# A change to a kernel

A Trainium2 kernel in raw Bass. Each change is traced through the code before it is run; then its result is given, and at the end why.

## The inputs

The reference program's inputs, by name, type and shape:

~~~text
x: float32 [8, 100, 512]
ctx_1024: float32 [8, 722, 512]
L0_attn_Wi: float32 [512, 512]
L0_attn_bi: float32 [512]
L0_attn_Wg: float32 [512, 512]
L0_attn_bg: float32 [512]
L0_attn_Wo: float32 [512, 512]
L0_attn_bo: float32 [512]
L0_xattn_gamma_media: float32 [512]
L0_xattn_beta_media: float32 [512]
L0_xattn_gamma_lat: float32 [512]
L0_xattn_beta_lat: float32 [512]
L0_xattn_Wq: float32 [512, 1024]
L0_xattn_bq: float32 [1024]
L0_xattn_Wkv: float32 [512, 2048]
L0_xattn_bkv: float32 [2048]
L0_xattn_Wo: float32 [1024, 512]
L0_xattn_bo: float32 [512]
L0_ffn_Wr: float32 [512, 8]
L0_ffn_br: float32 [8]
L0_ffn_W1: float32 [8, 512, 2048]
L0_ffn_W2: float32 [8, 2048, 512]
~~~

## The kernel

This version passes the check below. Parts that the changes do not touch are left out, as marked.

~~~python
from contextlib import ExitStack
import numpy as np
import concourse.bass as bass
from concourse import mybir
from concourse.alu_op_type import AluOpType as ALU
F32 = mybir.dt.float32
F32R = mybir.dt.float32r
I32 = mybir.dt.int32
ACT = mybir.ActivationFunctionType
AX = mybir.AxisListType.X
B, T, D = 8, 100, 512
MEDIA = 722
HEADS, DH = 8, 128
INNER = HEADS * DH
FFN, E = 2048, 8
P = 128
ND = D // P
NTOK = B * T
EPS = 1e-5
HALF = 4
HT = HALF * T
MC = -(-MEDIA // P)
KC = MC + 1
# ... lines 24 to 28 left out
DUP = P // 2
assert 0 < LAT0 < T and KLAST <= DUP
SH = [412, KEYS - 412]
ROWS = HEADS * T
RT = -(-ROWS // P)
RLAST = ROWS - (RT - 1) * P
GROUPS = [[0, 1], [2, 3], [4, 5, 6]]
GW = 2 * P + RLAST
TILE = 128
# ... lines 38 to 44 stand in the diff
NREC = 2 + E
def rows_of(tile):
    return RLAST if tile == RT - 1 else P
# ... lines 48 to 58 left out
        self.eng, self.sem, self.n, self.turn, self.per = eng, sem, 0, None, 0
    def add(self, ins):
        ins.then_inc(self.sem, 1)
        self.n += 1
        return ins
    def join(self):
        v = self.n if self.turn is None else self.turn * self.per + self.n
        self.eng.wait_ge(self.sem, v)
    def enter(self, turn, per):
        self.turn, self.per, self.start = turn, per, self.n
# ... lines 69 to 73 left out
        self.n, self.turn = self.start, None
class Ring:
    def __init__(self, banks, read, begin):
        self.banks, self.read, self.begin, self.n, self.turn, self.per = banks, read, begin, 0, 0, 0
    def at(self, turn, per, first):
        assert per % 2 == 0
        self.turn, self.per, self.n = turn, per, first
# ... lines 81 to 91 left out
class Memory:
    def __init__(self, nc):
        self.nc = nc
        self.at = -(-nc.sbuf_base // 64) * 64
        self.end = nc.sbuf_usable_end
        self.placed = []
    def __call__(self, name, shape, dtype=F32):
        size = int(np.prod(shape[1:])) * 4
        t = self.nc.alloc_sbuf_tensor_at(name, shape, dtype, offset=self.at)
        self.placed.append((t, self.at))
# ... lines 102 to 109 stand in the diff
    ctx = ExitStack()
    def sem(name):
        return ctx.enter_context(nc.semaphore(name))
    bank = [ctx.enter_context(nc.psum_tensor(f"bank{k}", [P, 512], F32)) for k in range(8)]
    def dram(name, shape, dtype=F32):
# ... lines 115 to 121 stand in the diff
    phalf = mem("phalf", [P, 16])
    gm = mem("gm", [P, D])
    bm = mem("bm", [P, D])
    bv = mem("bv", [P, HEADS])
    bk = mem("bk", [P, HEADS])
# ... lines 127 to 140 left out
    iota = mem("iota", [P, P])
# ... lines 142 to 151 stand in the diff
    xt_l = mem("xt_l", [P, ND, KEYS + 2], F32R)
    qt_h = mem("qt_h", [P, ND, ROWS + RLAST], F32R)
    qt_l = mem("qt_l", [P, ND, ROWS - RLAST], F32R)
    pr = [mem(f"pr{k}", [P, KPAD]) for k in range(3)]
# ... lines 156 to 162 stand in the diff
    x3b = mem("x3b", [P, D])
    x3t = mem("x3t", [P, ND, T])
    cqn = mem("cqn", [P, RT])
# ... lines 166 to 170 left out
    smx = mem("smx", [P, 6])
# ... lines 172 to 183 stand in the diff
    hs_l = mem.over(hs, "hs_l", [P, ND, NTOK], F32R)
    boa = mem.over(hs_h, "boa", [P, D])
# ... lines 186 to 214 stand in the diff
        wsl.append(mem(f"wsl{k}", [P, 4, FC], F32R))
    after = mem.at
    mem.at = raw_at
# ... lines 218 to 222 left out
    mem.at = after
# ... lines 224 to 248 left out
    s_x = [sem(f"s_xin{b}") for b in range(B)]
    s_w3 = [sem(f"s_w3_{k}") for k in range(3)]
    s_id, s_wk = sem("s_id"), sem("s_wk")
    s_wil = sem("s_wil")
    s_ca, s_wq, s_wb, s_cc, s_zout = sem("s_ca"), sem("s_wq"), sem("s_wb"), sem("s_cc"), sem("s_zout")
# ... lines 254 to 260 stand in the diff
    s_qout = [sem("s_qout0"), sem("s_qout1")]
    s_apart = sem("s_apart")
    s_rawz, s_lat = sem("s_rawz"), sem("s_lat")
    s_cp, s_ce, s_cout = sem("s_cp"), sem("s_ce"), sem("s_cout")
    s_raw, s_rawfree, s_mvr, s_rsr, s_apr, s_ln = (sem(n) for n in (
        "s_raw", "s_rawfree", "s_mvr", "s_rsr", "s_apr", "s_ln"))
    s_qb, s_qbfree, s_x1l, s_x1free, s_x2, s_x2out, s_cq, s_cqfree = (sem(n) for n in (
# ... lines 268 to 275 stand in the diff
        "s_lm", "s_gate", "s_oh", "s_rk", "s_ohv", "s_tp", "s_idx", "s_ctl"))
    s_w = [sem(f"s_w{k}") for k in range(4)]
    s_wh, s_wl, s_vused = sem("s_wh"), sem("s_wl"), sem("s_vused")
    s_gat, s_gfree, s_x3g, s_xtp, s_xth, s_xtl = (sem(n) for n in (
        "s_gat", "s_gfree", "s_x3g", "s_xtp", "s_xth", "s_xtl"))
    s_hp, s_gelu, s_htp, s_hth, s_htl, s_yp, s_yo, s_out, s_yofree = (sem(n) for n in (
# ... lines 282 to 293 stand in the diff
    for what, k in plan:
        if what in ("T+", "Q+", "S+", "N+", "PT+"):
# ... lines 296 to 306 stand in the diff
        return Ring(tbank, s_tread, 0), Ring(zbank, s_zread, 1)
    def batches(eng, body, chain=None, per=0):
        with eng.Fori(0, B - 1) as b:
# ... lines 310 to 316 left out
        for what, k in events:
# ... lines 318 to 325 left out
    norms = [("A", 0), ("A", 1), ("B", 0), ("B", 1), ("C", 0), ("C", 1)] + [("H", b) for b in range(HALF)]
    norms += [("A", 2), ("A", 3), ("B", 2), ("B", 3), ("C", 2), ("C", 3)]
# ... lines 328 to 333 stand in the diff
    pieces = [(1, 0), (1, 1), (1, 2), (2, 0), (1, 3), (2, 1), (2, 2), (2, 3)]
    piece_of = {p: n for n, p in enumerate(pieces)}
    NW = len(pieces)
    last_expert = E - 1
    def slots(eng, body, chain=None, per=0):
        eng.wait_ge(s_ctl, 1)
# ... lines 340 to 345 left out
        def expert(e):
            at = (lambda r: ctl[0:1, r, e:e + 1]) if isinstance(e, int) else (lambda r: ctl[0:1, r, bass.ds(e, 1)])
# ... lines 348 to 363 left out
    def split_products(pe, dest, pairs, start, stop):
        n = len(pairs)
        for k, ((lh, ll), (rh, rl)) in enumerate(pairs):
            pe.matmul(dest, lh, rh, start=start and k == 0, stop=False)
            pe.matmul(dest, lh, rl, start=False, stop=False)
            last = pe.matmul(dest, ll, rh, start=False, stop=stop and k == n - 1)
        return last
    with ctx:
        block = ctx.enter_context(nc.Block())
# ... lines 373 to 379 stand in the diff
                             allow_slow_non_contiguous=True).then_inc(s_cq, 16)
                sp.dma_start(cqn[0:RLAST, RT - 1:RT], d_c[b, m:ROWS].rearrange("(p o) -> p o", o=1)).then_inc(s_cq, 16)
            for b in range(B):
# ... lines 383 to 389 stand in the diff
            for k, name in enumerate(("WiT", "WgT", "WoT")):
                sp.dma_start(w3[k][:], a[name].rearrange("(c p) n -> p c n", p=P)).then_inc(s_w3[k], 16)
# ... lines 392 to 394 left out
            def load_latents(b):
                sp.dma_start(raw[MLAST:P, MC - 1, :], d_ln[b, 0:LAT0, :]).then_inc(s_lat, 16)
# ... lines 397 to 405 left out
            loads_c = [(desc[:], a["desc"]), (eid[:], a["eid"]), (tokv[0:T, :], a["tokv"]),
                       (before[:], a["before"]), (ones[:], a["ones"]), (ones8[:], a["ones"][:, 0:E]),
                       (inner[:], a["inner"]), (sizes[:], a["sizes"]),
                       (iota[:], a["iota"]), (brb[:], bc(a["br"], E)), (bv[:], a["bv"]),
                       (wr[:], a["Wr"].rearrange("(c p) e -> p c e", p=P))]
# ... lines 411 to 442 stand in the diff
            sp.dma_start(d_tok[NTOK:NTOK + 1, :], x2b[0:1, :]).then_inc(s_zout, 16)
            sp.dma_start(x1b[0:T, :], d_x1[0]).then_inc(s_x1l, 16)
            sp.wait_ge(s_zout, 16)
            sp.sem_inc(s_x2out, 16)
            def batch(b, events):
                more = ("T+", 0) in events
                if more:
                    sp.wait_ge(s_rawfree, b + 1)
                    load_context(b + 1, b + 1)
                    load_latents(b + 1)
                    sp.wait_ge(s_qbfree, b + 1)
                    load_queries(b + 1)
                    sp.wait_ge(s_cqfree, b + 1)
                    load_bias_rows(b + 1)
                else:
                    sp.wait_ge(s_qbfree, B)
                    load_weights(0, 0, range(2))
                    sp.wait_ge(s_vused, 1)
                    load_weights(0, 0, range(2, 4))
                sp.wait_ge(s_x2, b + 1)
                sp.dma_start(d_tok[bass.ds(b * T, T), :], x2b[0:T, :]).then_inc(s_x2out, 16)
                if more:
                    sp.dma_start(x1b[0:T, :], d_x1[b + 1]).then_inc(s_x1l, 16)
# ... lines 466 to 477 left out
        def _(pool):
# ... lines 479 to 509 left out
            for b in range(B):
                pool.wait_ge(s_xha, b + 1)
                pool.tensor_tensor(xin[0:T, b, :], xin[0:T, b, :], boa[0:T, :], ALU.add).then_inc(s_xr, 1)
# ... lines 513 to 516 left out
            norm_rows(0)
# ... lines 518 to 526 stand in the diff
                ch.add(pool.tensor_scalar(rsx[0:T, 1:2], rsx[0:T, 0:1], EPS, 0.0, ALU.add, ALU.add))
# ... lines 528 to 530 left out
                pool.sem_inc(s_rsx, 1)
            def run(b, events):
                for what, k in events:
                    if what == "R" and k == 0:
                        router_std(b)
                    elif what == "X":
                        pool.wait_ge(s_xnh, b * KC + k + 1)
                        if k < KC - 1:
                            pool.tensor_tensor(xn_l[:, k, :], raw[:, k, :], xn_h[:, k, :].bitcast(F32), ALU.subtract
                                               ).then_inc(s_xnl, 1)
                        else:
                            part = (slice(DUP, P), k, slice(None))
                            pool.wait_ge(s_xnl, b * KC + k)
                            pool.tensor_tensor(xn_l[part], raw[part], xn_l[part].bitcast(F32), ALU.subtract
                                               ).then_inc(s_xnl, 1)
# ... lines 546 to 552 stand in the diff
            batches(pool, lambda b, events: steps(run, b, events), ch, POOL_B)
            router_std(B)
            pool.wait_ge(s_idx, 1)
            pool.wait_ge(s_x2out, 16 * (B + 1))
            pool.sem_inc(s_yofree, 1)
# ... lines 558 to 582 left out
        def _(pe):
# ... lines 584 to 606 left out
            for b, chunks in ([(0, [0, 1, 2]), (1, [0, 1, 2]), (0, [3]), (1, [3])]
# ... lines 608 to 613 left out
                cols = slice(b * T, (b + 1) * T)
# ... lines 615 to 620 left out
            def latents(half):
                for bb in range(HALF):
                    b = half * HALF + bb
                    pe.wait_ge(s_lnr, b + 1)
                    if b >= 2:
                        pe.wait_ge(s_tel, b - 1)
                    for c in range(ND):
                        last = pe.transpose(tbank[b % 2][:, c * T:(c + 1) * T], xh[0:T, b, c * P:(c + 1) * P],
# ... lines 629 to 660 stand in the diff
            def apart():
                pe.sem_inc(s_apart, 1)
            def run(b, events):
                for what, k in events:
                    if what == "T":
# ... lines 666 to 669 left out
                        t, _, _ = tb.take()
                        r = tcols(k)[1]
                        if r < P:
                            apart()
# ... lines 674 to 696 stand in the diff
                        for half in range(2):
                            cols = slice(at, at + SH[half])
# ... lines 699 to 712 left out
                    elif what == "PT":
                        pe.wait_ge(s_p, b * RT + k + 1)
                        r = rows_of(k)
                        for chunks in (range(0, 4), range(4, KC)):
                            tb.free(pe)
                            t, _, _ = tb.take()
# ... lines 719 to 830 left out
        def _(act):
# ... lines 832 to 843 left out
            for e in range(ND):
                if e >= 2:
                    act.wait_ge(s_hsc, e - 1)
                for w, dst in enumerate((ug, gg)):
                    for half in range(2):
                        act.wait_ge(s_ugp, n + 1)
                        act.activation(dst[e % 2][:, half * HT:(half + 1) * HT], bank[n % 4][:, 0:HT],
                                       (ACT.Identity, ACT.Sigmoid)[w], bias=ab[:, w, e:e + 1]).then_inc(s_ugs, 1)
# ... lines 852 to 854 left out
                    act.wait_ge(s_xr, B)
# ... lines 856 to 885 stand in the diff
            def run(b, events):
                for what, k in events:
                    if what == "T":
                        t, _, n = tb.take()
                        act.wait_ge(s_tb, n)
                        c0, w = tcols(k)
                        act.copy(xt_h[:, :, c0:c0 + w], t[:].rearrange("p (c n) -> p c n", c=ND)[:, :, 0:w]
                                 ).then_inc(s_hi, 1)
                    elif what == "X":
                        if k < KC - 1:
                            act.copy(xn_h[:, k, :], raw[:, k, :]).then_inc(s_xnh, 1)
                        else:
# ... lines 898 to 906 stand in the diff
                            act.copy(sl[half][0:RLAST, 0:SH[half]], s_pair[k % 2][half][RLAST:2 * RLAST, 0:SH[half]]
                                     ).then_inc(s_slc, 1)
                    elif what in "SE":
                        if k == 0:
                            act.wait_ge(s_padp, 1)
                        act.wait_ge(s_nb, b * RT + k + 1)
# ... lines 913 to 923 left out
                    elif what == "PT":
# ... lines 925 to 927 left out
                        for chunks in (range(0, 4), range(4, KC)):
                            t, _, u = tb.take()
# ... lines 930 to 983 left out
        def _(dve):
            ch = Chain(dve, s_dve)
            def stats(st, mv, src):
                ch.add(dve.bn_stats(st, src))
                ch.join()
                return ch.add(dve.bn_aggr(mv, st))
# ... lines 990 to 1000 stand in the diff
                    r = MLAST if c == MC - 1 else P
                    ch.add(dve.bn_aggr(mvr[0:r, c, :], str_[0:r, c, :]))
                tally(s_mvr)
            def rows_norm(turn):
                dve.wait_ge(s_rsr, turn + 1)
                for c in range(MC):
                    r = MLAST if c == MC - 1 else P
                    dve.tensor_scalar(raw[0:r, c, :], raw[0:r, c, :], mvr[0:r, c, 0:1], rsr[0:r, c:c + 1],
                                      ALU.subtract, ALU.mult).then_inc(s_apr, 1)
            def low(dst, src, high):
                return dve.tensor_tensor(dst, src, high.bitcast(F32), ALU.subtract)
# ... lines 1012 to 1014 left out
            def low_rows(b, n, src, done):
                dve.wait_ge(s_tha, n + 1)
                part = (slice(None), slice(None), slice(b * T, (b + 1) * T))
# ... lines 1018 to 1029 left out
            for b in range(B):
                dve.tensor_scalar(xh[0:T, b, :], xin[0:T, b, :], mva[0:T, 0, b, 0:1], rsa[0:T, 0, b:b + 1],
                                  ALU.subtract, ALU.mult).then_inc(s_xha, 1)
            for b in range(B):
# ... lines 1034 to 1041 stand in the diff
                ch.add(dve.tensor_scalar(og[:], g[:], -1.0, 1.0, ALU.mult, ALU.add))
                ch.join()
                ch.add(dve.tensor_tensor(u[:], u[:], og[:], ALU.mult))
                ch.add(dve.memset(g[:].rearrange("p (b t) -> p b t", b=B)[:, :, 0:1], 0.0))
                ch.join()
# ... lines 1047 to 1054 stand in the diff
                    for b in bs:
                        dve.wait_ge(s_op, b + 1)
# ... lines 1057 to 1059 left out
                        dve.sem_inc(s_x1, 1)
# ... lines 1061 to 1077 left out
                elif what == "C":
# ... lines 1079 to 1083 left out
                    for b in bs:
# ... lines 1085 to 1092 stand in the diff
            tb, zb = rings()
            hi = [0, 0]
            def high_part():
                hi[0] += 1
                dve.wait_ge(s_hi, hi[1] * HI_USES + hi[0])
# ... lines 1098 to 1100 left out
            def run(b, events):
                for what, k in events:
                    if what == "T":
                        t, read, _ = tb.take()
                        high_part()
                        c0, w = tcols(k)
# ... lines 1107 to 1123 stand in the diff
                            tally(s_cqfree)
                    elif what == "S":
                        s0, s1 = s_pair[k % 2]
                        m = rows_of(k)
                        if k < RT - 1:
                            dve.wait_ge(s_s, b * RT + k + 1)
                        else:
                            for half in range(2):
                                dve.wait_ge(s_slc, b * 2 + half + 1)
                                part = (slice(0, RLAST), slice(0, SH[half]))
# ... lines 1134 to 1153 left out
                    elif what == "PT":
# ... lines 1155 to 1157 left out
                        for chunks in (range(0, 4), range(4, KC)):
                            t, read, _ = tb.take()
                            high_part()
                            n = len(chunks)
                            part = (slice(None), slice(chunks[0], chunks[0] + n), slice(col, col + r))
# ... lines 1163 to 1176 left out
                    elif what == "Y":
# ... lines 1178 to 1182 left out
                        dve.wait_ge(s_x1l, b * 16 + 16)
                        dve.wait_ge(s_x2out, b * 16 + 16)
                        ch.add(dve.tensor_tensor(x2b[0:T, :], z[0:T, :], x1b[0:T, :], ALU.add))
# ... lines 1186 to 1193 stand in the diff
                        dve.sem_inc(s_apart, 1)
# ... lines 1195 to 1206 left out
                    elif what == "R" and k == 3:
                        t, read, _ = router_bank[0]
# ... lines 1209 to 1214 left out
            def batch(b, events):
                tb.at(b, TB_USES, TB0)
                zb.at(b, ZB_USES, 0)
                hi[0], hi[1] = HI0, b
# ... lines 1219 to 1225 stand in the diff
            dve.wait_ge(s_lnout, 16 * B)
            ch.add(dve.memset(xn_h[DUP:P, KC - 1, :].bitcast(F32), 0.0))
# ... lines 1228 to 1344 left out
def kernel(**inputs):
# ... lines 1346 to 1349 left out
    arrays = {
# ... lines 1351 to 1358 left out
        "bk": t(src["L0_xattn_bkv"][:INNER].reshape(HEADS, P).T),
        "bv": t(src["L0_xattn_bkv"][INNER:].reshape(HEADS, P).T), "Wo_x": src["L0_xattn_Wo"], "bo_x": src["L0_xattn_bo"],
# ... lines 1361 to 1366 stand in the diff
        "before": np.triu(np.ones((P, P), np.float32), 1) - np.float32(1),
        "inner": np.broadcast_to((np.arange(B) > 0).astype(np.float32), (P, E, B)).copy(),
# ... lines 1369 to 1381 left out
~~~

## The check

Each version is built for the chip and then run in the instruction-level simulator with its race detector on. The run must end, and the outputs must be finite and agree with the reference within bounds. A version can fail by a data race, a semaphore race, a deadlock, NaN or inf, wrong values, a read of memory that it has not written, or a refusal by the build. The simulator fills memory that was never written with NaN and refuses most reads of bytes that still belong to an earlier tile.

## Change 1, to the kernel above

~~~diff
--- before.py
+++ after.py
@@ -38,7 +38,7 @@
 NOV = NTOK // TILE
 NSLOT = E + NOV + 2
 LAST_SLOT = E + NOV - 1
-N_CA, N_WB, N_CC = 9, 2, 12
+N_CA, N_WB, N_CC = 10, 2, 12
 POOL_B, DVE_B = 4 + 2 * MC, 58
 FC = 512
 NF = FFN // FC
@@ -102,8 +102,8 @@
         self.at += -(-size // 64) * 64
         assert self.at <= self.end, (name, self.at, self.end)
         return t
-    def over(self, other, name, shape, dtype=F32):
-        at = [at for t, at in self.placed if t is other][0]
+    def over(self, other, name, shape, dtype=F32, skip=0):
+        at = [at for t, at in self.placed if t is other][0] + skip * 4
         return self.nc.alloc_sbuf_tensor_at(name, shape, dtype, offset=at)
 def build(nc, a, out):
     mem = Memory(nc)
@@ -115,7 +115,7 @@
         return nc.dram_tensor(name, shape, dtype, kind="Internal").ap()
     d_ln = dram("scr_latents", (B, T, D))
     d_x1 = dram("scr_x1", (B, T, D))
-    d_q = dram("scr_q", (B, P, ROWS))
+    d_q = dram("scr_q", (B, P, HEADS * ND * T))
     d_c = dram("scr_c", (B, ROWS))
     d_tok = dram("scr_tokens", (NTOK + 1, D))
     ident = mem("ident", [P, P])
@@ -142,10 +142,11 @@
     before = mem("before", [P, P])
     ones = mem("ones", [P, P])
     base = mem.at
-    wk = mem("wk", [P, HEADS, D])
     wv = mem("wv", [P, ND, INNER])
     wo = mem("wo", [P, HEADS, D])
-    base_b = mem.at
+    qf = mem("qf", [P, HEADS, ND, T])
+    base_b = base + 6 * ND * D * 4
+    mem.at = base_b
     xn_h = mem("xn_h", [P, KC, D], F32R)
     xn_l = mem("xn_l", [P, KC, D], F32R)
     xt_h = mem("xt_h", [P, ND, KEYS + 2], F32R)
@@ -156,7 +157,6 @@
     pt_h = mem("pt_h", [P, KC, GW], F32R)
     pt_l = mem("pt_l", [P, KC, GW], F32R)
     zt = mem("zt", [P, ND, GW])
-    qb = mem("qb", [P, ROWS])
     ot = mem("ot", [P, ROWS])
     x1b = mem("x1b", [P, D])
     x2b = mem("x2b", [P, D])
@@ -172,12 +172,18 @@
     sl = [mem(f"sl{k}", [P, SH[k]]) for k in range(2)]
     rsm = mem("rsm", [P, 8])
     mem.at = base
-    w3 = [mem(f"w3_{k}", [P, ND, D]) for k in range(3)]
-    w3_h = [mem(f"w3_h{k}", [P, ND, D], F32R) for k in range(3)]
+    w3 = [mem(f"w3_{k}", [P, ND, D]) for k in range(2)]
+    w3_h = [mem(f"w3_h{k}", [P, ND, D], F32R) for k in range(2)]
+    w3.append(mem("w3_2", [P, ND, D]))
+    w3_h.append(mem("w3_h2", [P, ND, D], F32R))
     w3_l = [mem.over(w3[k], f"w3_l{k}", [P, ND, D], F32R) for k in range(3)]
-    crow = mem.over(w3_h[1], "crow", [P, HEADS, HALF, T])
-    mem.at = base_b
+    wk = mem.over(w3[0], "wk", [P, HEADS, D])
+    wk_l = mem.over(w3[0], "wk_l", [P, HEADS, D], F32R)
+    wk_h = mem.over(w3_h[0], "wk_h", [P, HEADS, D], F32R)
+    assert mem.at == base_b
     xin = mem("xin", [P, B, D])
+    st = [mem.over(xin, "st0", [P, HALF, ND, T])]
+    st.append(mem.over(xin, "st1", [P, HALF, ND, T], skip=HALF * ND * T))
     xh = mem("xh", [P, B, D])
     hs = mem("hs", [P, ND, NTOK])
     hs_h = mem("hs_h", [P, ND, NTOK], F32R)
@@ -186,29 +192,36 @@
     wq = mem("wq", [P, ND, INNER])
     wq_h = mem("wq_h", [P, ND, INNER], F32R)
     wq_l = mem.over(wq, "wq_l", [P, ND, INNER], F32R)
-    qa = mem("qa", [P, HEADS, HALF, T])
-    mem.at -= HEADS * HALF * T * 4
+    qa = mem.over(hs, "qa", [P, HEADS, HT])
+    qa_l = mem.over(hs, "qa_l", [P, HEADS, HT], F32R)
+    qa_h = mem("qa_h", [P, HEADS, HT], F32R)
+    mem.at -= HEADS * HT * 4
     ug = [mem(f"ug{k}", [P, NTOK]) for k in range(2)]
     gg = [mem(f"gg{k}", [P, NTOK]) for k in range(2)]
     xa_h = mem("xa_h", [P, ND, NTOK], F32R)
     xa_l = mem("xa_l", [P, ND, NTOK], F32R)
     og = mem("og", [P, NTOK])
+    c8 = mem.over(og, "c8", [P, 2, HT])
     gl = mem("gl", [P, D])
     bl = mem("bl", [P, D])
     box = mem("box", [P, D])
     ab = mem("ab", [P, 2, ND])
     bq = mem("bq", [P, HEADS])
-    bqs = mem("bqs", [P, HEADS])
+    bkm = mem("bkm", [P, HEADS, HEADS])
+    bkm_h = mem("bkm_h", [P, HEADS, HEADS], F32R)
+    bkm_l = mem("bkm_l", [P, HEADS, HEADS], F32R)
     sta = mem("sta", [P, B, 6])
     mva = mem("mva", [P, 3, B, 2])
     rsa = mem("rsa", [P, 3, B])
     mem.at = base
-    stage = [mem(f"stage{k}", [P, 4, FC]) for k in range(4)]
+    late = [mem(f"stage{k}", [P, 4, FC]) for k in (2, 3)]
     xg_h = mem("xg_h", [P, ND, TILE], F32R)
     xg_l = mem("xg_l", [P, ND, TILE], F32R)
     ht_h = [mem(f"ht_h{k}", [P, 4, TILE], F32R) for k in range(2)]
     ht_l = [mem(f"ht_l{k}", [P, 4, TILE], F32R) for k in range(2)]
     ohp = mem("ohp", [P, B, P])
+    stage = [mem(f"stage{k}", [P, 4, FC]) for k in (0, 1)] + late
+    assert mem.at == base_b
     wsh, wsl = [], []
     for k in range(8):
         wsh.append(mem(f"wsh{k}", [P, 4, FC], F32R))
@@ -254,7 +267,8 @@
     s_dve, s_act, s_pool = sem("s_dve"), sem("s_act"), sem("s_pool")
     s_mva, s_rsa, s_xha, s_tpa, s_tea = sem("s_mva"), sem("s_rsa"), sem("s_xha"), sem("s_tpa"), sem("s_tea")
     s_wa, s_wah, s_wal, s_tha, s_hsh, s_hsl = (sem(n) for n in ("s_wa", "s_wah", "s_wal", "s_tha", "s_hsh", "s_hsl"))
-    s_lnout, s_bqs, s_padq, s_padp = sem("s_lnout"), sem("s_bqs"), sem("s_padq"), sem("s_padp")
+    s_lnout, s_bkm, s_padq, s_padp = sem("s_lnout"), sem("s_bkm"), sem("s_padq"), sem("s_padp")
+    s_wkh, s_wkl, s_qah, s_qal, s_qd = sem("s_wkh"), sem("s_wkl"), sem("s_qah"), sem("s_qal"), sem("s_qd")
     s_ugp, s_ugs, s_hsc, s_xr = sem("s_ugp"), sem("s_ugs"), sem("s_hsc"), sem("s_xr")
     s_op, s_x1, s_lnr, s_x1r = sem("s_op"), sem("s_x1"), sem("s_lnr"), sem("s_x1r")
     s_tpl, s_tel, s_qp, s_qe, s_out_a = sem("s_tpl"), sem("s_tel"), sem("s_qp"), sem("s_qe"), sem("s_out_a")
@@ -268,8 +282,8 @@
         "s_qb", "s_qbfree", "s_x1l", "s_x1free", "s_x2", "s_x2out", "s_cq", "s_cqfree"))
     s_tb, s_zb = sem("s_tb"), sem("s_zb")
     s_tread, s_zread = [sem("s_tread0"), sem("s_tread1")], [sem("s_zread0"), sem("s_zread1")]
-    s_hi, s_xnh, s_xnl, s_s, s_nb, s_exp, s_p, s_qp2, s_qread = (sem(n) for n in (
-        "s_hi", "s_xnh", "s_xnl", "s_s", "s_nb", "s_exp", "s_p", "s_qp2", "s_qread"))
+    s_hi, s_xnh, s_xnl, s_s, s_nb, s_exp, s_p, s_qread = (sem(n) for n in (
+        "s_hi", "s_xnh", "s_xnl", "s_s", "s_nb", "s_exp", "s_p", "s_qread"))
     s_slc = sem("s_slc")
     s_mvx, s_rsx, s_x3, s_x3t, s_lp = (sem(n) for n in ("s_mvx", "s_rsx", "s_x3", "s_x3t", "s_lp"))
     s_lm, s_gate, s_oh, s_rk, s_ohv, s_tp, s_idx, s_ctl = (sem(n) for n in (
@@ -282,12 +296,12 @@
         "s_hp", "s_gelu", "s_htp", "s_hth", "s_htl", "s_yp", "s_yo", "s_out", "s_yofree"))
     def bc(vec, n, parts=P):
         return vec.rearrange("(o n) -> o n", o=1).broadcast_to([parts, n])
-    plan = [("PT", 1), ("S", 2), ("R", 0), ("Z", (0, 0)), ("Z", (0, 1)), ("N", 2), ("S", 3), ("L+", 0), ("Z", (0, 2)),
-            ("N", 3), ("Z", (0, 3)), ("PT", 2), ("V", 0), ("PT", 3), ("S", 4), ("R", 1), ("Z", (1, 0)), ("N", 4),
-            ("Z", (1, 1)), ("L+", 1), ("R", 2), ("S", 5), ("R", 3), ("N", 5), ("S", 6), ("Z", (1, 2)), ("Z", (1, 3)),
-            ("E", 6), ("N", 6), ("PT", 4), ("V", 1), ("PT", 5), ("Q+", 0), ("Q+", 1), ("PT", 6), ("Q+", 2), ("Q+", 3),
-            ("Z", (2, 0)), ("T+", 0), ("T+", 1), ("Z", (2, 1)), ("T+", 2), ("T+", 3), ("Q+", 4), ("Z", (2, 2)),
-            ("T+", 4), ("T+", 5), ("Q+", 5), ("Q+", 6), ("T+", 6), ("Q+", 7), ("Z", (2, 3)), ("S+", 0), ("X+", 0),
+    plan = [("PT", 1), ("S", 2), ("R", 0), ("Z", (0, 0)), ("Z", (0, 1)), ("N", 2), ("S", 3), ("B+", 0), ("Z", (0, 2)),
+            ("N", 3), ("Z", (0, 3)), ("PT", 2), ("B+", 1), ("V", 0), ("PT", 3), ("S", 4), ("R", 1), ("Z", (1, 0)),
+            ("N", 4), ("Z", (1, 1)), ("L+", 0), ("R", 2), ("S", 5), ("R", 3), ("N", 5), ("S", 6), ("Z", (1, 2)),
+            ("Z", (1, 3)), ("E", 6), ("N", 6), ("PT", 4), ("V", 1), ("PT", 5), ("PT", 6),
+            ("Z", (2, 0)), ("Q+", 0), ("T+", 0), ("T+", 1), ("Z", (2, 1)), ("Q+", 1), ("T+", 2), ("T+", 3),
+            ("Z", (2, 2)), ("Q+", 2), ("T+", 4), ("T+", 5), ("T+", 6), ("Q+", 3), ("Z", (2, 3)), ("S+", 0), ("X+", 0),
             ("X+", 1), ("V", 2), ("N+", 0), ("S+", 1), ("X+", 2), ("X+", 3), ("N+", 1), ("PT+", 0), ("Y", 0),
             ("X+", 4), ("X+", 5), ("X+", 6)]
     first = []
@@ -296,11 +310,10 @@
             first.append((what[:-1], k))
         if what == "T+":
             first.append(("X", k))
-    TB0, HI0 = KC + 2, KC + 2 * ND + 2
+    TB0, HI0 = KC + 2, KC + ND + 2
     TB_USES = KC + 2 * RT + 1
     ZB_USES = 3 * (ND + 1) + 1
-    HI_USES = KC + 2 * ND + 2 * RT
-    qbank = [bank[2], bank[3], bank[0], bank[1]]
+    HI_USES = KC + ND + 2 * RT
     s_pair = [(bank[0], bank[1]), (bank[2], bank[3])]
     tbank, zbank = (bank[4], bank[5]), (bank[6], bank[7])
     def rings():
@@ -328,6 +341,17 @@
     norms += [("H", b) for b in range(HALF, B)]
     obank = [bank[6], bank[7], bank[0], bank[1], bank[2], bank[3], bank[6], bank[7]]
     stds = [e for e in norms if e[0] in "AB"]
+    q_units = []
+    for half in range(2):
+        q_units += [("q", half, h, 0) for h in range(HEADS)]
+        q_units += [("k", half, h, dc) for h in range(HEADS) for dc in range(ND)]
+    by_act = [what == "q" or dc % 2 == 0 for what, _, _, dc in q_units]
+    def free_unit(eng, u):
+        mine = by_act[u]
+        eng.wait_ge(s_qe if mine else s_qd, sum(x == mine for x in by_act[:u + 1]))
+    def stage_rows(half, h):
+        last = half * (HEADS + HEADS * ND) + HEADS + h * ND + ND - 1
+        return sum(by_act[:last + 1]), last + 1 - sum(by_act[:last + 1])
     slot_plan = [("M", 0), ("W", 0), ("M", 1), ("H", 0), ("W", 1), ("M", 2), ("H", 1), ("W", 2), ("O", 0), ("W", 3),
                  ("G", 1), ("M", 3), ("H", 2), ("W", 4), ("O", 1), ("X", 1), ("H", 3), ("W", 5), ("O", 2), ("W", 6),
                  ("O", 3), ("R", 0), ("K", 1), ("W", 7)]
@@ -373,7 +397,7 @@
         @block.sync
         def _(sp):
             def load_queries(b):
-                sp.dma_start(qb[:], d_q[b]).then_inc(s_qb, 16)
+                sp.dma_start(qf[:].rearrange("p h c t -> p (h c t)"), d_q[b]).then_inc(s_qb, 16)
             def load_bias_rows(b):
                 m = (RT - 1) * P
                 sp.dma_start(cqn[:, 0:RT - 1], d_c[b, 0:m].rearrange("(i p) -> p i", p=P),
@@ -383,7 +407,8 @@
                 sp.dma_start(xin[0:T, b, :], a["x"][b]).then_inc(s_x[b], 16)
             loads_a = [(ident[:], a["ident"]), (phalf[:], a["phalf"]), (boa[:], bc(a["bo_a"], D)),
                        (ab[:], a["ab"]), (bq[:], a["bq"]), (gl[:], bc(a["gl"], D)), (bl[:], bc(a["bl"], D)),
-                       (box[:], bc(a["bo_x"], D)), (gm[:], bc(a["gm"], D)), (bm[:], bc(a["bm"], D)), (bk[:], a["bk"])]
+                       (box[:], bc(a["bo_x"], D)), (gm[:], bc(a["gm"], D)), (bm[:], bc(a["bm"], D)), (bk[:], a["bk"]),
+                       (bkm[:], a["mask8"])]
             assert len(loads_a) - 2 == N_CA
             for dst, src in loads_a[:2]:
                 sp.dma_start(dst, src).then_inc(s_id, 16)
@@ -411,32 +436,35 @@
             for dst, src in loads_c:
                 sp.dma_start(dst, src).then_inc(s_cc, 16)
             assert len(loads_c) == N_CC
-            sp.wait_ge(s_op, B)
+            sp.wait_ge(s_ugp, 4 * ND)
             sp.dma_start(wk[:], a["WkT"].rearrange("(h p) d -> p h d", p=P)).then_inc(s_wk, 16)
             for b in range(B):
                 sp.wait_ge(s_lnr, b + 1)
                 sp.dma_start(d_ln[b], xh[0:T, b, :]).then_inc(s_lnout, 16)
+            for b in range(B):
+                sp.wait_ge(s_x1r, b + 1)
+                sp.dma_start(d_x1[b], xin[0:T, b, :]).then_inc(s_out_a, 16)
             sp.wait_ge(s_lnout, 16 * B)
             load_latents(0)
             for half in range(2):
-                sp.wait_ge(s_qe, HEADS * (half + 1))
-                if half:
+                for h in range(HEADS):
+                    acts, dves = stage_rows(half, h)
+                    sp.wait_ge(s_qe, acts)
+                    sp.wait_ge(s_qd, dves)
+                    sp.dma_start(d_q[half * HALF:(half + 1) * HALF, :, h * ND * T:(h + 1) * ND * T].rearrange(
+                        "b p n -> p b n"), st[h % 2][:].rearrange("p b c t -> p b (c t)")).then_inc(s_qout[h % 2], 16)
+                sp.wait_ge(s_ce, half + 1)
+                sp.dma_start(d_c[half * HALF:(half + 1) * HALF, :].rearrange("b (h t) -> h b t", h=HEADS),
+                             c8[0:HEADS, half, :].rearrange("h (b t) -> h b t", b=HALF)).then_inc(s_cout, 16)
+                if not half:
+                    sp.wait_ge(s_op, B)
+                    for s in s_qout:
+                        sp.wait_ge(s, 16 * HEADS // 2)
                     load_queries(0)
-                for bb in range(HALF):
-                    sp.dma_start(d_q[half * HALF + bb].rearrange("p (h t) -> p h t", h=HEADS), qa[:, :, bb, :]
-                                 ).then_inc(s_qout[half], 16)
-                sp.wait_ge(s_ce, HEADS * (half + 1))
-                for bb in range(HALF):
-                    b = half * HALF + bb
-                    sp.dma_start(d_c[b:b + 1, :].rearrange("o (h t) -> o h t", h=HEADS), crow[0:1, :, bb, :]
-                                 ).then_inc(s_cout, 16)
-                if not half:
-                    for b in range(B):
-                        sp.wait_ge(s_x1r, b + 1)
-                        sp.dma_start(d_x1[b], xin[0:T, b, :]).then_inc(s_out_a, 16)
-            sp.wait_ge(s_cout, 16 * B)
+            sp.wait_ge(s_cout, 16 * 2)
             sp.wait_ge(s_padq, 1)
             load_bias_rows(0)
+            sp.wait_ge(s_qp, len(q_units))
             sp.dma_start(wv[:], a["Wv"].rearrange("(c p) n -> p c n", p=P)).then_inc(s_wb, 16)
             sp.dma_start(wo[:], a["Wo_x"].rearrange("(h p) n -> p h n", p=P)).then_inc(s_wb, 16)
             sp.wait_ge(s_out_a, 16 * B)
@@ -518,9 +546,18 @@
             for n, (what, g) in enumerate(stds):
                 k, bs = 1 + "AB".index(what), slice(2 * g, 2 * g + 2)
                 inv_std(rsa[0:T, k, bs], mva[0:T, k, bs, 1], 2, T, s_mva, n + 2, s_rsa)
+            def low_queries(half):
+                for h in range(HEADS):
+                    pool.wait_ge(s_qah, half * HEADS + h + 1)
+                    free_unit(pool, half * HEADS * (1 + ND) + h)
+                    pool.tensor_tensor(qa_l[:, h, :], qa[:, h, :], qa_h[:, h, :].bitcast(F32), ALU.subtract
+                                       ).then_inc(s_qal, 1)
             pool.wait_ge(s_lnr, B)
             for b in range(B):
                 pool.tensor_tensor(xin[0:T, b, :], xin[0:T, b, :], box[0:T, :], ALU.add).then_inc(s_x1r, 1)
+            pool.wait_ge(s_x1r, B)
+            low_queries(0)
+            low_queries(1)
             def router_std(turn):
                 pool.wait_ge(s_mvx, turn + 1)
                 apart()
@@ -546,7 +583,7 @@
                         if k == KC - 1:
                             pool.wait_ge(s_xnl, b * KC + KC)
                             pool.sem_inc(s_rawfree, 1)
-                    elif what == "L" and k == 0:
+                    elif what == "B" and k == 1:
                         rows_std(b)
                         norm_rows(b)
             run(0, first)
@@ -629,32 +666,40 @@
                                             ident[0:T, 0:T])
                     last.then_inc(s_tpl, 1)
             latents(0)
+            u = 0
             for half in range(2):
+                cols = slice(half * HT, (half + 1) * HT)
                 pe.wait_ge(s_tel, HALF * (half + 1))
                 for h in range(HEADS):
-                    n = half * HEADS + h
-                    if n < 4:
-                        pe.wait_ge(s_x1, n + 3)
-                    if n >= 4:
-                        pe.wait_ge(s_qe, n - 3)
-                    cols = slice(half * HT, (half + 1) * HT)
+                    if u < 4:
+                        pe.wait_ge(s_x1, u + 3)
+                    else:
+                        free_unit(pe, u - 4)
                     split_products(
-                        pe, bank[n % 4][:, 0:HT],
+                        pe, bank[u % 4][:, 0:HT],
                         [((wq_h[:, c, h * P:(h + 1) * P], wq_l[:, c, h * P:(h + 1) * P]),
                           (xa_h[:, c, cols], xa_l[:, c, cols])) for c in range(ND)], True, True).then_inc(s_qp, 1)
+                    u += 1
                 if not half:
                     latents(1)
                 for h in range(HEADS):
-                    n = half * HEADS + h
-                    pe.wait_ge(s_qe, n + 1)
-                    if n == 0:
-                        pe.wait_ge(s_x1, B)
-                    if n >= 2:
-                        pe.wait_ge(s_ce, n - 1)
-                    pe.matmul(zbank[n % 2][0:1, 0:HT], bk[:, h:h + 1], qa[:, h, :, :].rearrange("p b t -> p (b t)"),
-                              start=True, stop=True).then_inc(s_cp, 1)
-            pe.wait_ge(s_ce, 2 * HEADS)
-            pe.wait_ge(s_wk, 16)
+                    pe.wait_ge(s_wkl, h // 4 + 1)
+                    pe.wait_ge(s_qal, half * HEADS + h + 1)
+                    for dc in range(ND):
+                        free_unit(pe, u - 4)
+                        part = (slice(None), h, slice(dc * P, (dc + 1) * P))
+                        split_products(pe, bank[u % 4][:, 0:HT], [((wk_h[part], wk_l[part]), (qa_h[:, h, :], qa_l[:, h, :]))],
+                                       True, True).then_inc(s_qp, 1)
+                        u += 1
+                if not half:
+                    pe.wait_ge(s_x1, B)
+                    pe.wait_ge(s_bkm, 1)
+                split_products(pe, zbank[half][0:HEADS, 0:HT],
+                               [((bkm_h[:, h, :], bkm_l[:, h, :]), (qa_h[:, h, :], qa_l[:, h, :])) for h in range(HEADS)],
+                               True, True).then_inc(s_cp, 1)
+            pe.wait_ge(s_ce, 2)
+            for u in range(len(q_units) - 4, len(q_units)):
+                free_unit(pe, u)
             tb, zb = rings()
             for s in s_zread:
                 pe.sem_inc(s, 1)
@@ -674,23 +719,10 @@
                         for c in range(ND):
                             last = pe.transpose(t[:, c * P:c * P + r], raw[0:r, k, c * P:(c + 1) * P], ident[0:r, 0:r])
                         last.then_inc(s_tb, 1)
-                    elif what == "Q":
-                        dc, hg = k // 2, k % 2
-                        if k == 0:
-                            pe.wait_ge(s_qb, b * 16 + 16)
-                        if k >= 4:
-                            pe.wait_ge(s_qread, b * 2 * ND + k - 3)
-                        elif not isinstance(b, int) or b > 0:
-                            pe.wait_ge(s_exp, b * RT - (k < 2))
-                        for hh in range(4):
-                            h = hg * 4 + hh
-                            last = pe.matmul(qbank[k % 4][:, hh * T:(hh + 1) * T], wk[:, h, dc * P:(dc + 1) * P],
-                                             qb[:, h * T:(h + 1) * T], start=True, stop=True)
-                        last.then_inc(s_qp2, 1)
                     elif what == "S":
                         if k == 0:
                             tb.all_read(pe)
-                            pe.wait_ge(s_qread, (b + 1) * 2 * ND)
+                            pe.wait_ge(s_qread, (b + 1) * ND)
                         elif k >= 2:
                             pe.wait_ge(s_exp, b * RT + k - 1)
                         at = 0
@@ -856,30 +888,40 @@
                 act.copy(hs_h[:, e, :], hs[:, e, :]).then_inc(s_hsh, 1)
                 if e < 2:
                     high_weight(3 + e)
-            act.wait_ge(s_bqs, 1)
             act.wait_ge(s_hsl, ND)
+            for k in range(2):
+                act.wait_ge(s_wk, 16)
+                act.copy(wk_h[:, 4 * k:4 * k + 4, :], wk[:, 4 * k:4 * k + 4, :]).then_inc(s_wkh, 1)
             def latents(half):
                 for b in range(half * HALF, (half + 1) * HALF):
                     act.wait_ge(s_tpl, b + 1)
                     act.copy(xa_h[:, :, b * T:(b + 1) * T], tbank[b % 2][:, 0:ND * T].rearrange("p (c t) -> p c t", c=ND)
                              ).then_inc(s_tha, 1)
             latents(0)
-            for half in range(2):
-                for h in range(HEADS):
+            act.wait_ge(s_op, B)
+            for u, (what, half, h, dc) in enumerate(q_units):
+                if what == "q":
+                    act.wait_ge(s_qp, u + 1)
+                    act.activation(qa[:, h, :], bank[u % 4][:, 0:HT], ACT.Identity, bias=bq[:, h:h + 1]).then_inc(s_qah, 1)
+                    act.activation(qa_h[:, h, :], bank[u % 4][:, 0:HT], ACT.Identity, bias=bq[:, h:h + 1]
+                                   ).then_inc(s_qe, 1)
+                    if h == HEADS - 1 and not half:
+                        latents(1)
+                        act.wait_ge(s_out_a, 16 * B)
+                elif by_act[u]:
                     n = half * HEADS + h
-                    act.wait_ge(s_qp, n + 1)
-                    if half and not h:
-                        act.wait_ge(s_qout[0], 16 * HALF)
-                        act.wait_ge(s_cout, 16 * HALF)
-                    act.activation(qa[:, h, :, :].rearrange("p b t -> p (b t)"), bank[n % 4][:, 0:HT], ACT.Identity,
-                                   bias=bqs[:, h:h + 1], scale=float(DH) ** -0.5).then_inc(s_qe, 1)
-                if not half:
-                    latents(1)
-                for h in range(HEADS):
-                    n = half * HEADS + h
-                    act.wait_ge(s_cp, n + 1)
-                    act.copy(crow[0:1, h, :, :].rearrange("p b t -> p (b t)"), zbank[n % 2][0:1, 0:HT]
-                             ).then_inc(s_ce, 1)
+                    if n >= 2:
+                        act.wait_ge(s_qout[h % 2], 16 * (n // 2))
+                    act.wait_ge(s_qp, u + 1)
+                    act.activation(st[h % 2][:, :, dc, :], bank[u % 4][:, 0:HT].rearrange("p (b t) -> p b t", b=HALF),
+                                   ACT.Identity, scale=float(DH) ** -0.5).then_inc(s_qe, 1)
+                if (what, h, dc) == ("k", HEADS - 1, ND - 1):
+                    act.wait_ge(s_cp, half + 1)
+                    act.activation(c8[0:HEADS, half, :], zbank[half][0:HEADS, 0:HT], ACT.Identity,
+                                   scale=float(DH) ** -0.5).then_inc(s_ce, 1)
+            act.wait_ge(s_cout, 16 * 2)
+            for s in s_qout:
+                act.wait_ge(s, 16 * HEADS)
             act.wait_ge(s_out_a, 16 * B)
             act.wait_ge(s_lnout, 16 * B)
             tb, zb = rings()
@@ -898,9 +940,12 @@
                             act.copy(xn_h[0:DUP, k, :], raw[0:DUP, k, :])
                             act.copy(xn_l[:, k, :], raw[:, k, :]).then_inc(s_xnh, 1)
                     elif what == "Q":
-                        dc, hg = k // 2, k % 2
-                        act.wait_ge(s_qp2, b * 2 * ND + k + 1)
-                        act.copy(qt_h[:, dc, hg * 4 * T:(hg + 1) * 4 * T], qbank[k % 4][:, 0:4 * T]).then_inc(s_hi, 1)
+                        if k == 0:
+                            act.wait_ge(s_qb, b * 16 + 16)
+                            if not isinstance(b, int) or b > 0:
+                                act.wait_ge(s_s, b * RT)
+                        act.copy(qt_h[:, k, 0:ROWS].rearrange("p (h t) -> p h t", h=HEADS), qf[:, :, k, :]
+                                 ).then_inc(s_hi, 1)
                     elif what == "S" and k == RT - 1:
                         act.wait_ge(s_s, b * RT + k + 1)
                         for half in range(2):
@@ -990,11 +1035,14 @@
             def tally(s):
                 ch.join()
                 dve.sem_inc(s, 1)
-            def rows_stats(turn):
-                dve.wait_ge(s_raw, turn * 32 + 32)
-                for c in range(MC):
+            def rows_stats(turn, part):
+                if part == 0:
+                    dve.wait_ge(s_raw, turn * 32 + 32)
+                for c in range(part * MC // 2, (part + 1) * MC // 2):
                     r = MLAST if c == MC - 1 else P
                     ch.add(dve.bn_stats(str_[0:r, c, :], raw[0:r, c, :]))
+                if part == 0:
+                    return
                 ch.join()
                 dve.sem_inc(s_apart, 1)
                 for c in range(MC):
@@ -1034,8 +1082,12 @@
                 low_rows(b, b, bank[b], s_tea)
             low_weight(1)
             dve.wait_ge(s_ca, 16 * N_CA)
-            ch.add(dve.tensor_scalar(bqs[:], bq[:], float(DH) ** -0.5, None, ALU.mult))
-            tally(s_bqs)
+            ch.add(dve.tensor_tensor(bkm[:], bkm[:], bk[:].unsqueeze(2).broadcast_to([P, HEADS, HEADS]), ALU.mult))
+            ch.join()
+            ch.add(dve.tensor_copy(bkm_h[:], bkm[:]))
+            ch.join()
+            ch.add(low(bkm_l[:], bkm[:], bkm_h[:]))
+            tally(s_bkm)
             for e in range(ND):
                 g, u = gg[e % 2], ug[e % 2]
                 dve.wait_ge(s_ugs, 4 * e + 4)
@@ -1047,8 +1099,11 @@
                 dve.tensor_tensor_scan(hs[:, e, :], g[:], u[:], 0.0, ALU.mult, ALU.add).then_inc(s_hsc, 1)
                 dve.wait_ge(s_hsh, e + 1)
                 low(hs_l[:, e, :], hs[:, e, :], hs_h[:, e, :]).then_inc(s_hsl, 1)
-                if e < 2:
-                    (rows_stats, rows_norm)[e](0)
+                if e == 0:
+                    rows_stats(0, 0)
+                    rows_stats(0, 1)
+                elif e == 1:
+                    rows_norm(0)
             for what, g in norms:
                 bs = range(2 * g, 2 * g + 2)
                 if what == "A":
@@ -1085,8 +1140,22 @@
                         dve.scalar_tensor_tensor(xh[0:T, b, :], xh[0:T, b, :], rsa[0:T, 2, b:b + 1], bl[0:T, :],
                                                  ALU.mult, ALU.add).then_inc(s_lnr, 1)
                 elif what == "H":
+                    if g == HALF:
+                        for k in range(2):
+                            dve.wait_ge(s_wkh, k + 1)
+                            part = (slice(None), slice(4 * k, 4 * k + 4), slice(None))
+                            low(wk_l[part], wk[part], wk_h[part]).then_inc(s_wkl, 1)
                     low_rows(g, B + g, tbank[g % 2], s_tel)
-            dve.wait_ge(s_qe, 2 * HEADS)
+            dve.wait_ge(s_out_a, 16 * B)
+            for u, (what, half, h, dc) in enumerate(q_units):
+                if not by_act[u]:
+                    n = half * HEADS + h
+                    if n >= 2:
+                        dve.wait_ge(s_qout[h % 2], 16 * (n // 2))
+                    dve.wait_ge(s_qp, u + 1)
+                    dve.tensor_scalar(st[h % 2][:, :, dc, :], bank[u % 4][:, 0:HT].rearrange("p (b t) -> p b t", b=HALF),
+                                      float(DH) ** -0.5, None, ALU.mult).then_inc(s_qd, 1)
+            dve.wait_ge(s_qp, len(q_units))
             ch.add(dve.memset(x2b[:], 0.0))
             ch.add(dve.memset(cqn[:], 0.0))
             tally(s_padq)
@@ -1107,17 +1176,14 @@
                         low(xt_l[:, :, c0:c0 + w], t[:].rearrange("p (c n) -> p c n", c=ND)[:, :, 0:w],
                             xt_h[:, :, c0:c0 + w]).then_inc(read, 1)
                     elif what == "Q":
-                        dc, hg = k // 2, k % 2
                         high_part()
-                        cols = slice(hg * 4 * T, (hg + 1) * 4 * T)
-                        if hg:
-                            n = 4 * T - RLAST
-                            low(qt_h[:, dc, ROWS:ROWS + RLAST], qbank[k % 4][:, n:4 * T], qt_h[:, dc, ROWS - RLAST:ROWS])
-                            cols = slice(4 * T, ROWS - RLAST)
-                        else:
-                            n = 4 * T
-                        low(qt_l[:, dc, cols], qbank[k % 4][:, 0:n], qt_h[:, dc, cols]).then_inc(s_qread, 1)
-                        if k == 2 * ND - 1:
+                        m, n = (HEADS - 1) * T, T - RLAST
+                        low(qt_l[:, k, 0:m].rearrange("p (h t) -> p h t", t=T), qf[:, 0:HEADS - 1, k, :],
+                            qt_h[:, k, 0:m].rearrange("p (h t) -> p h t", t=T))
+                        low(qt_l[:, k, m:m + n], qf[:, HEADS - 1, k, 0:n], qt_h[:, k, m:m + n])
+                        low(qt_h[:, k, ROWS:ROWS + RLAST], qf[:, HEADS - 1, k, n:T], qt_h[:, k, m + n:ROWS]
+                            ).then_inc(s_qread, 1)
+                        if k == ND - 1:
                             dve.sem_inc(s_qbfree, 1)
                             dve.wait_ge(s_cq, b * 32 + 32)
                             ch.add(dve.tensor_copy(cq[:], cqn[:]))
@@ -1186,8 +1252,10 @@
                         ch.join()
                         dve.sem_inc(read, 1)
                         dve.sem_inc(s_x2, 1)
+                    elif what == "B":
+                        rows_stats(b, k)
                     elif what == "L":
-                        (rows_stats, rows_norm)[k](b)
+                        rows_norm(b)
                     elif what == "R" and k == 0:
                         ch.add(dve.bn_stats(stx[0:T, :], x2b[0:T, :]))
                         ch.join()
@@ -1219,7 +1287,8 @@
                 steps(run, b, events)
             split_at = first.index(("S", 0))
             run(0, first[:split_at])
-            dve.wait_ge(s_qout[1], 16 * HALF)
+            for s in s_qout:
+                dve.wait_ge(s, 16 * HEADS)
             for k in range(3):
                 ch.add(dve.memset(pr[k][:], 0.0))
             dve.wait_ge(s_out_a, 16 * B)
@@ -1361,6 +1430,7 @@
         "Wr": src["L0_ffn_Wr"], "br": src["L0_ffn_br"], "W1": src["L0_ffn_W1"], "W2": src["L0_ffn_W2"],
         "ident": np.eye(P, dtype=np.float32),
         "phalf": np.full((P, 16), -0.5, np.float32),
+        "mask8": np.broadcast_to(np.eye(HEADS, dtype=np.float32), (P, HEADS, HEADS)).copy(),
         "desc": np.broadcast_to(np.arange(E, 0, -1, dtype=np.float32), (P, B, E)).copy(),
         "eid": np.broadcast_to(np.arange(E, dtype=np.float32), (P, B, E)).copy(),
         "tokv": np.arange(-NTOK, 0, dtype=np.float32).reshape(B, T).T.copy(),
~~~

### Trace

1. Hunks in order.
- `N_CA` 9→10; `over` gains `skip`.
- `d_q` becomes `(B, P, HEADS*ND*T)`.
- Persistent area: `wk` leaves, `qf` enters, `base_b = base + 6*ND*D*4`; `qb` goes.
- Phase A: `w3` reordered, `wk`, `wk_l`, `wk_h` laid over it; `st0`, `st1` over `xin`; `qa`, `qa_l` over `hs`; `qa_h`; `c8` over `og`; `bkm*`.
- Expert phase: `stage` order changes.
- Semaphores: `s_bqs` and `s_qp2` go; `s_bkm, s_wkh, s_wkl, s_qah, s_qal, s_qd` come.
- Plan: 8 `Q+` become 4; `L+` splits into `B+` 0, 1 and `L+` 0; `HI0`, `HI_USES` follow.
- SP, Pool, PE, Act and DVE: the key projection moves to phase A; in the loop `Q` only splits `qf` into `qt_h`, `qt_l`.

2. Counts. `loads_a` has 12 entries, minus 2 is 10, matching `N_CA`. `first` holds 7 T, 4 Q and one PT of two parts: `HI0 = 7+4+2`. The plan has 7 T, 4 Q, 14 PT parts: `HI_USES` agrees. The DVE chain per batch keeps MC `bn_stats` and MC `bn_aggr`, so 58 stands.

3. Space. `wv` 16384 bytes, `wo` 16384, `qf` 12800: 45568 within 49152. In the expert phase, `late` 16384, `xg` 4096, `ht` 8192, `ohp` 4096, `stage0/1` 16384 make 49152, so `mem.at == base_b` holds. Phase A's six 8 KiB blocks also give 49152. `stage0/1` lie over `qf`, `late` over `wv`, matching the `s_qbfree` and `s_vused` waits.

4. Is `wk` loaded over live `w3`? SP waits `s_ugp, 4*ND` = 16, the last of four groups of four U/G matmuls. Act copies `wk_h` after `s_wk`; DVE subtracts in place after `s_wkh`; PE waits `s_wkl, h // 4 + 1`. These accesses are ordered.

5. Units. Each half has 8 q and 32 k units, 80 in all. Bank is `u % 4`; unit 4 waits for unit 0 through `s_qe` = 1. Unit 9 (dc 1) is DVE's, so unit 13 waits `s_qd` = 1. Units 0 to 3 wait `s_x1` 3 to 6, matching `obank` entries 2 to 5. Bank 6 or 7 for `bkm` comes after `s_x1, B`. No bank is shared by two engines at once.

6. `qa` over `hs`: Act waits `s_op, B` first, after the last PE read of `hs_l`. Pool's `qa_l` waits `s_qah` and the `s_qe` of the same head. Half 1 rewrites `qa` only after Act has waited `s_cp, 1`, which follows every half-0 product. `qa_h` takes 12800 bytes, exactly over `ug` and `gg`, dead by `s_hsl`.

7. Staging. `st0` and `st1` fill 12800 of `xin`'s 16384 bytes; both writers wait `s_out_a, 16*B`. For n = 2 the wait is `s_qout[0] >= 16`, for n = 15 it is `s_qout[1] >= 112`; the DMA on each parity is alone in flight. `stage_rows(0, 0)` gives 10 and 2: eight q plus two k on Act, two on DVE. Layout `(h c t)` agrees between `d_q`, `st` and `qf`.

8. Could the new order deadlock? DVE finishes `H 7` before its units. Act runs `latents(1)` after q head 7, then waits `s_out_a`, which needs Pool's `s_x1r`, which needs only `s_lnr, B` from DVE's `C` norms, and SP. PE `latents(1)` needs `s_tel` up to 6, given by H 0 to 5. No cycle appears.

9. Phase overlap. `x2b` sits at base_b+117376, inside `xa_l` (116736 to 129536); DVE clears it after `s_qp, 80`. Act's `xt_h` and `xn_h` come after `s_cout, 32` and both `s_qout` at 128. `load_queries(0)` covers `w3_2`, `w3_h2`, and waits `s_op, B`. `wv`, `wo` wait `s_qp, 80`. All closed.

10. Did removing PE's `Q` drop the protection of the score banks? S+0 no longer meets `s_exp, b*RT`. It waits `s_qread, (b+1)*ND`; DVE raised that after `s_hi`, raised by Act's copies, issued after the exponentials of tiles 5 and 6. The Trainium skill states that ScalarE and VectorE queues are strict FIFO. Act's Q0 also waits `s_s, b*RT` before rewriting `qt_h`. This holds.

11. Indices in `Q`: m = 700, n = 68, m+n = 768 = ROWS−RLAST; `qt_l` has 768 columns, and the tail of 32 goes to `qt_h[800:832]`. Correct.

12. Who frees `qf`? Before, PE was the reader of `qb`, and DVE reached `dve.sem_inc(s_qbfree, 1)` only after `high_part()`, so Act's copy had completed after PE's matmuls. Now DVE itself reads `qf` in three `low(...)` calls. At k = 3 the last carries `.then_inc(s_qread, 1)`, and the next line is `dve.sem_inc(s_qbfree, 1)`, with no `ch.join()` and no wait on `s_qread`. Does that increment follow the reads? The Trainium skill's PSUM page says a sequencer-only increment waits only for dispatch of earlier instructions, not completion. The kernel treats it so elsewhere: `tally` joins first, and Pool waits `s_xnl` before `pool.sem_inc(s_rawfree, 1)`.

13. What acts on it? SP in `batch(0)`: `sp.wait_ge(s_qbfree, b + 1)`, then `load_queries(1)` writes all of `qf`. Another order for the first trip? SP's preceding waits are `s_out_a`, `s_zout` and `s_rawfree, 1`. In `first`, X 6 follows T 6 and precedes Q 3, so Pool can raise `s_rawfree` without Q 3. `s_cqfree`, which follows a join on DVE, is waited only after `load_queries(1)`. The body of `load_context` is left out. So DVE's reads of `qf[:, :, 3, :]` and the DMA write are unordered.

14. Later trips: `batch(1)` comes after SP's `s_x2, 1`, raised after a join in `Y`, behind Q+3 on DVE's FIFO; those are ordered. The last trip's `load_weights` over `qf` is covered likewise. The fault is the first trip only.

15. Remaining places. The B/L split: `rows_stats` takes c 0 to 2, then 3 to 5; Pool's `rows_std` runs at `B` 1, awaiting `s_mvr`; the norm follows at `L`. Pool operands lie in SBUF. `bkm` selects one output row per head, so `c8` is right.

16. Weighing: the projection's values, waits and space hold. The only fault found is the release of `qf`: `s_qbfree` rises while DVE may still read it, and the DMA for batch 1 writes it. The forecast is a data race on `qf`; the doubt is whether the simulator orders a bare increment after its engine's work.

Verdict before the run: it fails with a data race (chance of passing: 23 in 100).

### Result

The version failed with a data race.

~~~text
RaceCondition: Single-core race (core 0)
WRITE(qf_73) without proper synchronization with prior op READ(qf_73) which is DVE instruction #200, but this WRITE is only synchronized with DVE instructions through #197. The current op is SDMA packets on HWDGE queue of SP (qSPDynamicHW) engines 0,1,2,3,4,5,6,7,8,9,10,11,12,13,14,15 (#88 on engine 0).
Prior Instruction I-5344 : DVE TensorTensor wait:S[s_hi]>=11 out=[dt.float32r@qt_l_79_set+2304:[[3072, 128], [1, 700]]] in=[dt.float32@qf_73_set+300:[[3200, 128], [400, 7], [1, 100]], dt.float32@qt_h_78_set+2496:[[3328, 128], [1, 700]]] op=AluOpType.subtract 
Current Instruction I-386 :  SP DMACopy out=[dt.float32@qf_73_set:[[3200, 128], [1, 3200]], R64[SP_bcreg0_lo:SP_bcreg0_hi]] in=[dt.float32@scr_q_set:R[SP_tmp_384][[3200, 128], [1, 3200]], R64[SP_bcreg0_lo:SP_bcreg0_hi]] queue=qSPDynamicHW mode=Copy oob_is_err=True cce_op=AluOpType.bypass single_packet=False ant_dge_precooked=True  update:S[s_qb]+=16
~~~

## Trying a fix

Steps 12 and 13 found this fault: the prior READ, DVE #200 (I-5344), starts at qf+300, so k = 3, and I-386 is the load raising s_qb. The repair is to complete DVE's reads before s_qbfree rises; waiting for the fourth s_qread increment of the batch supplies that.

~~~diff
--- before.py
+++ after.py
@@ -1185,4 +1185,5 @@
                             ).then_inc(s_qread, 1)
                         if k == ND - 1:
+                            dve.wait_ge(s_qread, (b + 1) * ND)
                             dve.sem_inc(s_qbfree, 1)
                             dve.wait_ge(s_cq, b * 32 + 32)
~~~

Each Q piece raises s_qread once, on its third subtraction, so (b + 1) * ND is reached exactly when the reads of qf have completed, and PE already waits for that same count. Act's reads are covered through s_hi. DVE has issued the producers before its wait, so no deadlock appears, and the chain count of 58 is untouched. The remaining risk is a second fault, in later trips or the expert phase, that the early stop hid. Chance of passing: 83 in 100.

The patched version passed the check.

The run confirms that the unordered release was the one fault the check could find, with no second one behind it; the patched version was not run on a chip. The patch cures it: `dve.wait_ge(s_qread, (b + 1) * ND)` puts `s_qbfree` after completed reads. It rests on DVE's queue order for each piece's first two subtractions. DVE gives up issuing past the last subtraction before that completes. The projection's move stays whole.

## Why change 1 failed

The deciding rule is on the Trainium skill's PSUM page: a sequencer-only increment follows dispatch of earlier instructions, not their completion. Before the change PE read `qb`, and `high_part()` waited for Act's copy, which had itself waited for `s_qp2`, so the loaded buffer was no longer in use when the same increment was issued. A chip has no order in the failing version either, and could read batch 1's queries; not run.

The trace in hindsight. The forecast before the change's run was right. Steps 12 and 13 decided it, and they hold. The recount agrees with 45568, 49152, units 80, `s_qout` 112 and 128, and columns 700, 68 and 768. Step 9's 117376 rests on `KEYS` and `KPAD`, whose definitions are left out; 822 and 896 give it. Step 13 rested partly on the left-out `load_context`. The first result settles step 16's doubt: the simulator does not order a bare increment after its engine's work. It fits step 14's claim that the first trip is the faulty one. The patched version passed, so the check found no second fault behind the first.

To carry over. When a change moves the last read of a DMA-reloaded buffer to another engine, check that the release signal is attached to those reads or waits for their completion, or that another wait orders the reload after them, as in the later trips here. A bare semaphore increment issued after the reads does not by itself order the reload.
